# A change to a kernel

A Trainium2 kernel in raw Bass. Each change is traced through the code before it is run; then its result is given, and at the end why.

## The inputs

The reference program's inputs, by name, type and shape:

~~~text
x: float32 [6250, 128]
src: int32 [200000]
dst: int32 [200000]
edge_weight: float32 [200000]
L0_gnn_enc_w1: float32 [16, 4]
L0_gnn_enc_b1: float32 [16]
L0_gnn_enc_w2: float32 [8, 16]
L0_gnn_enc_b2: float32 [8]
L0_gnn_in_w: float32 [128, 128]
L0_gnn_in_b: float32 [128]
L0_gnn_lin_w1: float32 [128, 128]
L0_gnn_att_src1: float32 [8, 16]
L0_gnn_att_dst1: float32 [8, 16]
L0_gnn_att_edge1: float32 [8, 16]
L0_gnn_lin_edge_w1: float32 [128, 8]
L0_gnn_bias1: float32 [128]
L0_gnn_lin_w2: float32 [128, 128]
L0_gnn_att_src2: float32 [8, 16]
L0_gnn_att_dst2: float32 [8, 16]
L0_gnn_att_edge2: float32 [8, 16]
L0_gnn_lin_edge_w2: float32 [128, 8]
L0_gnn_bias2: float32 [128]
L0_gnn_g1: float32 [128]
L0_gnn_bn1: float32 [128]
L0_gnn_g2: float32 [128]
L0_gnn_bn2: float32 [128]
L0_gnn_jk_w: float32 [128, 384]
L0_gnn_jk_b: float32 [128]
L1_gnn_msg_w: float32 [256, 128]
L1_gnn_msg_b: float32 [128]
L1_gnn_msg_g: float32 [128]
L1_gnn_msg_beta: float32 [128]
L1_gnn_upd_w: float32 [256, 128]
L1_gnn_upd_b: float32 [128]
L1_gnn_upd_g: float32 [128]
L1_gnn_upd_beta: float32 [128]
L1_gnn_gate_w: float32 [128, 1]
L1_gnn_gate_b: float32 [1]
~~~

## The kernel

This version passes the check below. Parts that the changes do not touch are left out, as marked.

~~~python
import math
import concourse.bass as bass
from concourse import mybir
from contextlib import ExitStack, contextmanager
P = 128
N, E, F = 6250, 200000, 128
H, C = 8, 16
HID = 16
NB = -(-N // P)
NPAD = NB * P
LAST = N - (NB - 1) * P
TILES = -(-E // P)
G = 4
U = 4
AHEAD = 3
CH = P // H
HALF = P // 2
assert CH == G * U
SLOTS = -(-(TILES + NB - 1) // CH) * CH
# ... lines 20 to 35 left out
BIG = 1e30
EPS = 1e-5
SLOPE = 0.2
ROW1 = F + F + H + 1
ROW2 = F + H
DCOL1 = F + H + 2
AW = F + H + H + 1
REGION = -(-max(NB * ROW1, NW * WCOL) // 64) * 64
ARENA = 3 * REGION + 3480
# ... lines 45 to 47 left out
AX = mybir.AxisListType
ET = mybir.EngineType
class Relay:
    def __init__(self, sem, by=1):
        self.sem, self.by, self.n = sem, by, 0
    def after(self, *engines):
        for e in engines:
            if self.n:
                e.wait_ge(self.sem, self.n)
    def done(self, instruction):
        instruction.then_inc(self.sem, self.by)
        self.n += self.by
    def step(self, engine, emit):
        self.after(engine)
        self.done(emit())
class Build:
    def __init__(self, nc, ctx):
        self.nc, self.ctx, self.sems, self.used = nc, ctx, ctx, []
        self.pool, self.act, self.pe, self.dve, self.sp = nc.gpsimd, nc.scalar, nc.tensor, nc.vector, nc.sync
        self.arrived = [self.sem(f"rows_arrived{u}") for u in range(ROWS_MOST)]
# ... lines 68 to 70 left out
    def dram(self, name, shape, dt=fp32):
        return self.nc.dram_tensor(name, shape, dt, kind="Internal").ap()
    @contextmanager
    def phase(self):
        self.used = []
        with ExitStack() as self.sems:
            yield
            self.barrier()
            for s in self.used:
                self.pool.sem_clear(s)
        self.barrier()
    def sem(self, name):
# ... lines 83 to 85 left out
    def relay(self, name):
        return Relay(self.sem(name))
    def dmas(self, name):
        return Relay(self.sem(name), 16)
    def loop_wait(self, engine, sem, i, per, plus):
        engine.wait_ge(sem, i * per + plus)
    def barrier(self):
        self.nc.all_engine_barrier()
def table(region, width, at=0):
    return region[:, at:at + NB * width].rearrange("p (b w) -> p b w", w=width)
def rows(dram):
    return dram.rearrange("(b p) w -> p b w", p=P)
def constants(K):
    K.ident = K.sb("ident", [P, P])
    K.iota = K.sb("iota", [P, P])
    K.ones = K.sb("ones", [P, P])
    K.ident_bf = K.sb("ident_bf", [P, P], bf16)
    K.W2 = K.sb("W_node2", [P, F + 2 * H])
    K.JK = K.RA[:, 2 * NB * F:2 * NB * F + 3 * F].rearrange("p (s o) -> p s o", o=F)
    K.WM = K.sb("W_msg_upd", [P, 4, F])
# ... lines 106 to 108 left out
    K.vecs = K.sb("vectors", [P, len(names), F])
    K.vec = {n: K.vecs[:, k, :] for k, n in enumerate(names)}
    K.gate_b = K.sb("gate_b", [P, 1])
    K.Wbd = K.sb("enc_w1_diag", [4 * CH, 2, P])
    K.b1rep = K.sb("enc_b1_rep", [P, 1])
    K.Vbd = K.sb("edge_alpha_diag", [P, 2, 2, P])
    K.Vrep = K.sb("edge_alpha_rep", [P, 2, H])
    K.crow = K.sb("edge_alpha_const_row", [P, 2, H])
    K.to_right = K.sb("chunks_to_right", [P, H, CH + 1])
    K.to_left = K.sb("chunks_to_left", [P, H, CH + 1])
    K.carry = K.sb("last_chunk_to_carry", [P, H, CH + 1])
    K.SRC = K.sb("slot_src", [P, SLOTS + SRC_SPARE], i32)
    K.DL = K.sb("slot_local_dst", [P, SLOTS + SRC_SPARE], bf16)
    K.a_node = K.sb("a_src_a_dst", [P, NB, 2 * H])
    K.rows1, K.h0, K.h1 = K.dram("rows1", [NPAD, ROW1]), K.dram("h0", [NPAD, F]), K.dram("h1", [NPAD, F])
    K.rows2 = K.dram("rows2", [NPAD, ROW2])
def load(queue, relay, dst, src):
    relay.done(queue.dma_start(dst, src))
def column(vector):
    return vector.rearrange("(a f) -> a f", f=1)
def row_of(vector):
    return vector.rearrange("(a f) -> a f", a=1)
# ... lines 131 to 133 left out
        at = NB * DCOL1
        self.stage = R[:, at:at + NB * (ROW1 - F)].rearrange("p (b w) -> p b w", b=NB)
        at += NB * (ROW1 - F)
        self.h0 = table(R, F, at)
# ... lines 138 to 153 left out
        self.w1_rep = w[0:4 * CH, 830:830 + HID]
# ... lines 155 to 167 left out
        self.squares = p[:, 1300:1300 + P]
        self.minus_five = R[0:1, NB * DCOL1:NB * DCOL1 + H * P]
        assert at + 1440 <= 2 * REGION
        at = 2 * REGION + (NB + 1) * AW
# ... lines 172 to 176 left out
        self.x_T = R[:, at + 400:at + 400 + 6 * P].rearrange("p (u w) -> p u w", u=2)
# ... lines 178 to 180 left out
        self.step = R[0:1, at:at + VISITS].bitcast(i16)
# ... lines 182 to 186 left out
def prepare(K, D, edges):
    pool, pe, dve, sp, act, nc = K.pool, K.pe, K.dve, K.sp, K.act, K.nc
    T = Setup(K, edges)
    made, filled, cleared, copied_a = (K.relay(n) for n in ("const_made", "filled", "pass_cleared", "a_src_kept"))
    last_in, x_in, first_in, rows_in, rest_in = (K.dmas(n) for n in (
        "last_dst_in", "x_in", "first_weights_in", "edge_rows_kept", "weights_in"))
    block_out, block_back, keys_out, h0_out, sent, keys_first, ends_out, ends_in, links_out, wt_out = (K.dmas(n) for n in (
# ... lines 194 to 198 left out
    K.by_dst = table(K.RL, DCOL1)
    K.keys = K.dram("slot_keys", [2, (NW + 1) * CH * H * P])
    firsts, lasts = K.dram("chunk_firsts", [NW * CH + 2]), K.dram("chunk_lasts", [NW * CH + 2])
    K.links = K.dram("chunk_links", [NW, 4 * CH + 2])
    K.wt_dram = K.dram("slot_weight", [P, SLOTS])
# ... lines 204 to 206 left out
    K.slot_words, K.pair_words = slot_words[0:1, :].bitcast(i32), pair_words[0:1, :].bitcast(i32)
# ... lines 208 to 230 left out
    for to in (K.to_right, K.to_left, K.carry):
        cleared.done(pool.memset(to[:, :, :], 0.0))
    last_dst = D["dst"][0:FT * P].rearrange("(t e) -> t e", e=P)[:, P - 1:P]
    with nc.allow_non_contiguous_dma("one destination of every tile"):
        load(sp, last_in, T.lasts_i[:, 0:FT // P], last_dst[0:FT // P * P, :].rearrange("(c p) a -> p (c a)", p=P))
        load(sp, last_in, T.lasts_i[0:FT % P, FT // P:SC], last_dst[FT // P * P:FT, :])
    load_x(K, D, K.by_dst[:, :, 0:F], x_in)
    for a, flat in enumerate((D["src"], D["dst"], D["edge_weight"].bitcast(i32))):
        load(sp, rows_in, edge_rows[0:TILES - 1, a, :], flat[0:full].rearrange("(t e) -> t e", e=P))
        load(sp, rows_in, edge_rows[TILES - 1:TILES, a, 0:E - full], flat[full:E].rearrange("(t e) -> t e", t=1))
# ... lines 241 to 248 stand in the diff
    load(act, first_in, T.encb2, column(D["L0_gnn_enc_b2"]))
    load(act, first_in, K.vec["L0_gnn_in_b"], row_of(D["L0_gnn_in_b"]).broadcast_to([P, F]))
# ... lines 251 to 256 stand in the diff
    first_in.after(dve, pe)
    fold_attention(K, T, fold, 0, T.W1)
    last_in.after(dve)
    filled.after(dve)
    blocks_of_slots(K, T, place)
# ... lines 262 to 270 left out
        erows.done(pool.indirect_dma_start(out=T.erow_flat[:, c, :], out_offset=None,
                                           in_=edge_rows.rearrange("t a e -> t (a e)"),
                                           in_offset=bass.IndirectOffsetOnAxis(ap=T.tile_i[:, c:c + 1], axis=0)))
    K.arrived_before[ROWS_MOST - 1] += erows.n
    x_in.after(pe, act)
    filled.after(pe)
    fold.after(pe)
# ... lines 278 to 292 stand in the diff
    copied_a.done(pool.tensor_copy(K.a_node[:, :, 0:H], T.stage[:, :, F:F + H]))
    erows.after(act, dve, pe)
    multiplied.after(act)
    srcs.done(act.activation(T.srcf, T.erow[:, :, 0, :].bitcast(i32), ACT.Copy))
    turned = K.relay("slots_turned")
# ... lines 298 to 311 left out
    with nc.allow_non_contiguous_dma("both ends of every chunk, once"):
        for of, k, e in ((firsts, 0, 0), (lasts, 1, P - 1)):
            lanes = T.dstf[k * HALF:(k + 1) * HALF, :, e:e + 1]
            load(sp, ends_out, of[1:1 + whole * HALF].rearrange("(c m a) -> m c a", m=HALF, a=1), lanes[:, 0:whole, :])
            load(sp, ends_out, column(of[1 + whole * HALF:1 + whole * HALF + left]), lanes[0:left, whole, :])
            for k1 in range(2):
                load(sp, ends_out, of[1 + (NW - 1) * CH:1 + NW * CH].rearrange("(m k a) -> m k a", k=2, a=1)[:, k1, :],
# ... lines 319 to 325 stand in the diff
    srcs.after(pe)
    slot_columns(K, turned, wts, T.WT, T.erow[:, :, 2, :], act, 8)
    h0_out.after(sp)
    wts.after(sp)
    load(sp, wt_out, K.wt_dram, T.WT)
# ... lines 331 to 333 left out
    cleared.after(dve)
    place.after(pe)
    fold_rest(K, T, fold)
    ends_in.after(dve)
    h0_out.after(dve)
# ... lines 339 to 345 stand in the diff
    for relay in (made, filled, cleared, fold, place, srcs, words, wts, turned, evacuated, copied, squared, multiplied, copied_a,
                  links_out, wt_out, sent, h0_out, keys_first):
        relay.after(pe, act, dve, sp)
def attention_weights(K, T, D, queue, relay, l, W):
    load(queue, relay, W[:, 0:F], D[f"L0_gnn_lin_w{l}_T"])
    load(queue, relay, T.lin[:, l - 1, :], D[f"L0_gnn_lin_w{l}"])
    load(queue, relay, T.edge[:, l - 1, :], D[f"L0_gnn_lin_edge_w{l}"])
    for k, what in enumerate(("src", "dst", "edge")):
        load(queue, relay, T.att_col[:, 3 * (l - 1) + k:3 * (l - 1) + k + 1],
             D[f"L0_gnn_att_{what}{l}"].rearrange("h (c a) -> (h c) a", a=1))
def keep_keys(K, T, relay, c):
    sp, whole = K.sp, SLOTS // P
# ... lines 358 to 370 left out
def blocks_of_slots(K, T, place):
# ... lines 372 to 380 left out
    for c in range(SC):
        place.step(dve, lambda: dve.tensor_scalar(T.junk, T.thresh, T.sidx[:, c:c + 1], 0.0, ALU.is_le, ALU.add,
                                                  accum_out=T.blk[:, c:c + 1]))
# ... lines 384 to 388 left out
def node_rows(K, T, sent, h0_out):
    pe, act, dve, sp = K.pe, K.act, K.dve, K.sp
    turned, copied, multiplied, evacuated, squared = (K.relay("nodes_" + x) for x in (
        "turned", "copied", "multiplied", "evacuated", "squared"))
    groups = [range(b, min(b + 3, NB)) for b in range(0, NB, 3)]
    def turn(g):
        n = len(groups[g])
        if g >= 2:
            pe.wait_ge(copied.sem, g - 1)
# ... lines 398 to 400 left out
        act.wait_ge(turned.sem, g + 1)
        if g >= 2:
            act.wait_ge(multiplied.sem, g - 1)
        copied.done(act.activation(T.x_T[:, g % 2, 0:n * P], K.ps[:, g % 2, 0:n * P], ACT.Copy))
    turn(0)
    for g, blocks in enumerate(groups):
        if g + 1 < len(groups):
            turn(g + 1)
        n, b0 = len(blocks), blocks[0]
        out = K.ps[:, 2 + 3 * (g % 2):2 + 3 * (g % 2) + n, 0:F + 2 * H + F]
        pe.wait_ge(copied.sem, g + 1)
        if g >= 2:
            pe.wait_ge(evacuated.sem, g - 1)
        for j in range(n):
            last = pe.matmul(out[:, j, :], T.x_T[:, g % 2, j * P:(j + 1) * P], T.W1, start=True, stop=True)
        multiplied.done(last)
        for b in blocks:
            squared.step(act, lambda: act.activation(T.squares, K.by_dst[:, b, 0:F], ACT.Square,
                                                     accum_out=T.stage[:, b, F + H:F + H + 1]))
# ... lines 420 to 426 stand in the diff
        evacuated.done(dve.tensor_tensor(T.h0[:, b0:b0 + n, :], out[:, :, F + 2 * H:],
                                         K.vec["L0_gnn_in_b"].unsqueeze(1).broadcast_to([P, n, F]), ALU.add))
        if g % 4 == 3 or g == len(groups) - 1:
            a, z = groups[g // 4 * 4][0], blocks[-1] + 1
            evacuated.after(sp)
# ... lines 432 to 462 left out
    pe, dve, ps = K.pe, K.dve, K.ps
# ... lines 464 to 478 left out
def fold_rest(K, T, fold):
    pe, dve, ps = K.pe, K.dve, K.ps
# ... lines 481 to 500 left out
    fold.done(dve.tensor_reduce(means[:, 4:5], K.vec["L1_gnn_msg_b"], AX.X, ALU.add))
    fold.done(dve.tensor_reduce(means[:, 5:6], K.vec["L1_gnn_upd_b"], AX.X, ALU.add))
# ... lines 503 to 512 left out
    for l in (0, 1):
        for q in (0, 1):
            half = K.Vbd[:, l, q, q * (P // 2):(q + 1) * (P // 2)].rearrange("p (d h) -> p d h", h=H)
# ... lines 516 to 518 left out
    dve, sp = K.dve, K.sp
    s = K.relay("links_steps")
    w1 = CH + 1
    k0, after, lasts, previous = (T.ends[:, k, :] for k in range(4))
    goes, goes_on, whole, both = (T.ends[:, k, :] for k in range(4, 8))
# ... lines 524 to 537 left out
def project(K, name, sources, width, evacuate):
    pe, act, dve = K.pe, K.act, K.dve
    transposed, copied = K.relay(name + "_transposed"), K.relay(name + "_copied")
    multiplied, evacuated = K.relay(name + "_multiplied"), K.relay(name + "_evacuated")
    units = [(b, k) for b in range(NB) for k in range(len(sources))]
    def transpose(q):
        b, k = units[q]
        if q >= 2:
            pe.wait_ge(copied.sem, q - 1)
        transposed.done(pe.transpose(K.ps[:, q % 2, 0:P], sources[k][0][:, b, :], K.ident[:, :]))
        act.wait_ge(transposed.sem, q + 1)
        if q >= 2:
            act.wait_ge(multiplied.sem, q - 1)
        copied.done(act.activation(K.xT[:, q % 2, :], K.ps[:, q % 2, 0:P], ACT.Copy))
    transpose(0)
    for q, (b, k) in enumerate(units):
        if q + 1 < len(units):
            transpose(q + 1)
        pe.wait_ge(copied.sem, q + 1)
        if k == 0 and b >= 2:
            pe.wait_ge(evacuated.sem, b - 1)
        multiplied.done(pe.matmul(K.ps[:, 2 + b % 2, 0:width], K.xT[:, q % 2, :], sources[k][1],
                                  start=k == 0, stop=k == len(sources) - 1))
        if k == len(sources) - 1:
            dve.wait_ge(multiplied.sem, q + 1)
            evacuated.done(evacuate(b, K.ps[:, 2 + b % 2, 0:width]))
def load_x(K, D, out, relay):
    cut = (NB - 1) * P
    relay.done(K.sp.dma_start(out[:, 0:NB - 1, :], D["x"][0:cut, :].rearrange("(b p) w -> p b w", p=P)))
    relay.done(K.sp.dma_start(out[0:LAST, NB - 1, :], D["x"][cut:N, :]))
class Event:
    def __init__(self, K, name):
        self.K, self.sems = K, [K.sem(f"{name}{u}") for u in range(U)]
        for sem in self.sems:
            K.dve.sem_inc(sem, 1)
# ... lines 573 to 578 left out
        self.K, self.sems, self.each, self.before = K, sems, 16 * each, before
# ... lines 580 to 589 left out
        self.K, self.source, self.buffer, self.freed = K, source, buffer, freed
# ... lines 591 to 594 left out
        K, pool = self.K, self.K.pool
# ... lines 596 to 603 left out
    def __init__(self, K, name, onehot, onehotT, psT, used, weighted=None, scattered=None):
        self.K, self.onehot, self.onehotT, self.psT = K, onehot, onehotT, psT
        self.used, self.weighted, self.scattered = used, weighted, scattered
        self.made, self.transposed, self.out = (Event(K, f"{name}_onehot_{x}") for x in ("made", "transposed", "transposed_out"))
        self.weights_in = Event(K, name + "_onehot_weighted") if weighted is not None else None
    def make(self, i, v):
        K, dve = self.K, self.K.dve
# ... lines 611 to 617 left out
        K, act = self.K, self.K.act
# ... lines 619 to 624 left out
    def transpose(self, i, v):
        K, pe, act = self.K, self.K.pe, self.K.act
        self.made.wait(pe, i, v)
        self.out.wait(pe, i, v - 1)
        for j in range(G):
            last = pe.transpose(self.psT[v % 2][:, j, :], self.onehot[:, v % U, j, :], K.ident_bf[:, :])
        last.then_inc(self.transposed.at(v), 1)
        self.transposed.wait(act, i, v)
        self.used.wait(act, i, v - U)
        act.activation(self.onehotT[:, v % U, :, :], self.psT[v % 2], ACT.Copy).then_inc(self.out.at(v), 1)
# ... lines 635 to 646 left out
    _, values = K.nc.values_load_multi_w_load_instructions(words[0:1, first:first + count], engines=[kind],
                                                           skip_runtime_bounds_check_because=WITHIN)
# ... lines 649 to 655 left out
        self.K, self.spans = K, [list(s) for s in spans]
# ... lines 657 to 674 left out
        self.K, self.first = K, first
        self.row = ROW1 if first else ROW2
        self.dcol, self.d0 = (DCOL1, F) if first else (H, 0)
        self.xs0, self.as0 = (F, 2 * F) if first else (0, F)
        self.rows = 5 if first else 20
        acc0 = 2 * REGION
        spans = [(NB * DCOL1 if first else 0, acc0), (acc0 + (NB + 1) * AW, ARENA)]
        small = Arena(K, [ARENA - 1568, ARENA])
# ... lines 683 to 693 left out
        self.acc = K.RF[:, 0:(NB + 1) * AW].rearrange("p (b w) -> p b w", w=AW)
        K.acc = self.acc[:, 0:NB, :]
        self.rowbuf = A.take(self.rows, G, self.row)
        self.xs = A.take(16, G, F) if first else None
# ... lines 698 to 705 left out
        self.raw, self.L, self.T = A.take(WCOL), A.take(WCOL), A.take(WCOL)
# ... lines 707 to 714 left out
        ps = K.ps
# ... lines 716 to 726 left out
        self.made, self.transposed, self.turned, self.selected = event("made"), event("transposed"), event("turned"), event("selected")
        self.consumed, self.xs_copied, self.cast, self.columns = event("consumed"), event("xs_copied"), event("cast"), event("columns")
        self.weighted, self.scattered, self.added, self.rescaled = event("weighted"), event("scattered"), event("added"), event("rescaled")
# ... lines 730 to 733 left out
        self.lowered, self.topped, self.expd, self.refd = event("lowered"), event("topped"), event("expd"), event("refd")
# ... lines 735 to 738 left out
        self.kept = [K.sem(f"{n}edge2_kept{u}") for u in range(2)]
        self.each = 48 if first else 64
        self.before = list(K.arrived_before)
# ... lines 742 to 760 left out
    pool, K = E.K.pool, E.K
# ... lines 762 to 774 left out
    sp, K = E.K.sp, E.K
# ... lines 776 to 956 left out
def edge_act_softmax(E, z, p):
# ... lines 958 to 963 left out
    if p == 1 and E.first:
        act.wait_ge(E.hid, z + 1)
        for q in range(2):
            last = act.activation(E.hidden[:, q, 0:w], E.s1[:, q * WCOL:q * WCOL + w], ACT.Relu,
                                  bias=K.b1rep[:, 0:1], accum_out=K.hidden_sums[:, q, z:z + 1])
        last.then_inc(E.hid_out, 1)
    if p == 2 and E.first:
# ... lines 971 to 975 left out
        act.activation(E.e2[:, b, 0:w], E.s0[:, 0:w], ACT.Copy).then_inc(E.e2_out, 1)
    if p == 3:
# ... lines 978 to 980 left out
        act.activation(E.spread, breaks.unsqueeze(2).broadcast_to([1, 2, H, CH + 1]), ACT.Copy).then_inc(E.spread_out, 1)
    if p == 5:
        act.wait_ge(E.lowered, z + 1)
        act.activation(E.L[:, 0:w], E.L[:, 0:w], ACT.Exp).then_inc(E.expd, 1)
# ... lines 985 to 991 left out
    if p == 7 and z:
        act.wait_ge(E.diffed, z)
        act.activation(E.f, E.f, ACT.Exp).then_inc(E.f_out, 1)
def edge_dve(E):
    dve, K = E.K.dve, E.K
    for t in range(-3, VISITS + 18):
# ... lines 998 to 1000 left out
        if 0 <= u < VISITS:
            z, q = u // SPAN, u % SPAN
            w = E.w_ps[:, 0:slots_each(z) * P].rearrange("p (s h) -> p s h", h=H)[:, q * G:q * G + G, :]
            if E.first:
                dve.wait_ge(E.xs_copied, u + 1)
                xs = E.xs[:, u % 16, :, :]
            else:
                xs = E.rowbuf[:, u % E.rows, :, 0:F]
            dve.wait_ge(E.w_in, z + 1)
            at_least(dve, E.scattered, 2 * (u - 1))
            by_head = lambda x: x.rearrange("p g (h c) -> p g h c", c=C)
# ... lines 1012 to 1015 left out
        if 0 <= v < VISITS:
            at_least(dve, E.cast, v - ONEHOTS + 1)
            dve.tensor_tensor(E.onehot[:, v % ONEHOTS, :, :], E.iota.unsqueeze(1).broadcast_to([P, G, P]),
                              K.DL[:, v * G:v * G + G].unsqueeze(2).broadcast_to([P, G, P]), ALU.is_equal
                              ).then_inc(E.made, 1)
# ... lines 1021 to 1051 left out
def edge_rescale(E, u, block):
    dve, z = E.K.dve, u // SPAN
    dve.wait_ge(E.rescale_mm, z)
    dve.wait_ge(E.added, 2 * u)
    row = E.acc[:, bass.ds(block, 1), :].rearrange("p b w -> p (b w)")
    message = row[:, 0:F].rearrange("p (h c) -> p h c", c=C)
    dve.scalar_tensor_tensor(message, E.s1[:, 0:H].unsqueeze(2).broadcast_to([P, H, C]), 1.0, message, ALU.add, ALU.mult)
    dve.scalar_tensor_tensor(row[:, F:F + H], E.s1[:, 0:H], 1.0, row[:, F:F + H], ALU.add, ALU.mult).then_inc(E.rescaled, 1)
    dve.wait_ge(E.rescaled, z)
def edge_add(E, u, k, block):
# ... lines 1062 to 1064 left out
    row = E.acc[:, bass.ds(block, 2), :].rearrange("p b w -> p (b w)")
    dve.tensor_tensor(row, row, E.psB(k), ALU.add).then_inc(E.added, 1)
def edge_dve_softmax(E, z, p):
# ... lines 1068 to 1072 left out
    if p == 2:
# ... lines 1074 to 1077 left out
        dve.tensor_scalar(in_first, keys, keys[:, 0:1], -BIG, ALU.not_equal, ALU.mult).then_inc(E.marked, 1)
        dve.tensor_scalar(in_last, keys, keys[:, w - 1:w], -BIG, ALU.not_equal, ALU.mult).then_inc(E.marked, 1)
        dve.wait_ge(E.marked, 4 * z + 1)
        dve.tensor_scalar(starts[:, 1:w], ends[:, 0:w - 1], -BIG, None, ALU.mult).then_inc(E.marked, 1)
    if p == 3:
# ... lines 1083 to 1090 left out
        dve.scalar_tensor_tensor(L, raw, SLOPE, raw, ALU.mult, ALU.max).then_inc(E.leaked, 1)
        dve.wait_ge(E.leaked, z + 1)
        dve.tensor_tensor_scan(out=M, data0=starts, data1=L, initial=-BIG, op0=ALU.add, op1=ALU.max).then_inc(E.scanned, 1)
# ... lines 1094 to 1096 left out
    if p == 4:
# ... lines 1098 to 1101 left out
        dve.tensor_tensor_scan(out=flat(E.chain), data0=flat(E.spread), data1=E.s1[0:1, 0:2 * H * (CH + 1)],
                               initial=-BIG, op0=ALU.add, op1=ALU.max).then_inc(E.chained, 1)
        dve.wait_ge(E.chained, z + 1)
        got = E.chain[:, :, :, 0:CH].rearrange("a q h c -> a q c h")
# ... lines 1106 to 1109 left out
    if p == 5:
# ... lines 1111 to 1118 left out
        dve.tensor_tensor(L, L, M, ALU.subtract).then_inc(E.lowered, 1)
        at_least(dve, E.wt, z)
        dve.tensor_tensor(T, M, ends, ALU.mult).then_inc(E.topped, 1)
    if p == 7 and z:
        dve.wait_ge(E.refd, z)
        at_least(dve, E.rescale_mm, z - 1)
        dve.tensor_tensor(E.f, E.link[:, 0, 0, :], E.s1[0:1, 0:H], ALU.subtract).then_inc(E.diffed, 1)
# ... lines 1126 to 1142 left out
    edge_side_loads(E)
    edge_pe(E)
    edge_act(E)
    edge_dve(E)
def first_pass(K, D):
    E = Pass(K, 1)
# ... lines 1149 to 1155 stand in the diff
class Adder:
    def __init__(self, K, name, acc, psum, scattered, parts, span=1):
        self.K, self.acc, self.psum, self.scattered, self.parts, self.span = K, acc, psum, scattered, parts, span
        self.added = [Event(K, f"{name}_added{j}_") for j in range(parts)]
    def emit(self, i, v, j, block):
        dve = self.K.dve
        if j == 0:
            self.scattered.wait(dve, i, v)
        self.added[j - 1].wait(dve, i, v if j else v - 1)
        row = self.acc[:, bass.ds(block, self.span), :].rearrange("p b w -> p (b w)")
        dve.tensor_tensor(row, row, self.psum(v, j), ALU.add).then_inc(self.added[j].at(v), 1)
class Sheet:
# ... lines 1168 to 1171 left out
    def after(self, *engines):
        for r in [self.s] + self.runs:
            r.after(*engines)
    def step(self, engine, emit):
        self.after(engine)
        self.s.done(emit())
# ... lines 1178 to 1182 left out
    def tt(self, out, a, b, op):
        self.each(self.K.dve, lambda e, o, x, y: e.tensor_tensor(o, x, y, op), out, a, b,
                  last=self.K.pool if op in (ALU.add, ALU.subtract, ALU.mult) else None)
    def ts(self, out, a, x, y, op0, op1=None):
        self.each(self.K.dve, lambda e, o, i: e.tensor_scalar(o, i, x, y, op0, op1) if op1 is not None
                  else e.tensor_scalar(o, i, x, None, op0), out, a)
    def stt(self, out, a, x, b, op0, op1):
        self.each(self.K.dve, lambda e, o, i, y: e.scalar_tensor_tensor(o, i, x, y, op0, op1), out, a, b)
    def sum(self, out, a):
        self.each(self.K.dve, lambda e, o, i: e.tensor_reduce(o, i, AX.X, ALU.add), out, a)
    def copy(self, out, a):
        self.each(self.K.dve, lambda e, o, i: e.tensor_copy(o, i), out, a)
    def act(self, out, a, func, **kw):
        self.each(self.K.act, lambda e, o, i: e.activation(o, i, func, **kw), out, a)
    def reciprocal(self, out, a):
        self.each(self.K.dve, lambda e, o, i: e.reciprocal(o, i), out, a)
# ... lines 1199 to 1212 left out
    def layernorm(self, x, tmp, small, g=None, b=None):
        self.center(x, small)
        self.scale_rows(x, tmp, small, g, b)
def wide(small):
    return small.unsqueeze(2).broadcast_to([P, NB, F])
def by_column(vector):
# ... lines 1219 to 1299 stand in the diff
    dve, sp = K.dve, K.sp
    K.x1, K.prow = K.dram("x1", [NPAD, F]), K.dram("msg_rows", [NPAD, 3 * F], bf16)
    h0, h1 = table(K.RA, F), table(K.RA, F, NB * F)
    h2, x1 = table(K.RL, F), table(K.RL, F, NB * F)
    xin, tmp = table(K.RF, F), table(K.RF, F, NB * F)
    row = K.node_small[:, 0, :]
# ... lines 1306 to 1308 left out
    K.barrier()
    S.tt(x1, x1, by_column(K.vec["L0_gnn_jk_b"]), ALU.add)
    S.layernorm(x1, tmp, row)
    K.barrier()
    d.done(sp.dma_start(rows(K.x1), x1))
    pt, qt = table(K.RA, F), table(K.RL, F)
    def evacuate(b, ps):
        dve.tensor_copy(pt[:, b, :], ps[:, 0:F])
        return dve.tensor_tensor(qt[:, b, :], ps[:, F:2 * F], K.vec["L1_gnn_msg_b"], ALU.add)
    project(K, "msg", [(x1, K.WM[:, 0:2, :].rearrange("p s o -> p (s o)"))], 2 * F, evacuate)
    K.barrier()
# ... lines 1320 to 1328 left out
    K.barrier()
def message_pass(K):
# ... lines 1331 to 1337 left out
    squares = K.RL[:, 9300:9300 + U * G].rearrange("p (u g) -> p u g", u=U)
    rstd = K.RL[:, 9400:9400 + U * G].rearrange("p (u g) -> p u g", u=U)
# ... lines 1340 to 1342 left out
    summed, squared, rooted, inverted, scaled, ready, scattered = (
        Event(K, "message_" + x) for x in ("summed", "squared", "rooted", "inverted", "scaled", "ready", "scattered"))
    gather = Gather(K, "message", K.prow, rowbuf, [summed], 2)
    ones = OneHots(K, "message", onehot, onehotT, psT, summed, onehotW, scattered)
# ... lines 1347 to 1358 left out
    K.barrier()
    def sums(i, v, blocks):
        b = v % U
        gather.emit(i, v)
        ones.out.wait(pe, i, v)
# ... lines 1364 to 1371 left out
        last.then_inc(summed.at(v), 1)
        summed.wait(act, i, v)
# ... lines 1374 to 1376 left out
        last.then_inc(squared.at(v), 1)
        squared.wait(act, i, v)
        act.activation(rstd[:, b, :], squares[:, b, :], ACT.Sqrt, bias=eps, scale=1.0 / F).then_inc(rooted.at(v), 1)
    def scales(i, v, between):
        b = v % U
        rooted.wait(dve, i, v)
        dve.reciprocal(rstd[:, b, :], rstd[:, b, :]).then_inc(inverted.at(v), 1)
# ... lines 1384 to 1408 left out
    for i in range(TURNS):
        for v in range(U):
# ... lines 1411 to 1419 left out
            ones.weights_in.wait(pe, i, v)
            adder.added[-1].wait(pe, i, v - 1)
# ... lines 1422 to 1428 left out
def update(K, D, out):
    dve, sp, pe, pool = K.dve, K.sp, K.pe, K.pool
    acc = K.acc
    x1, msg = table(K.RA, F), table(K.RA, F, NB * F)
    new, tmp = table(K.RL, F), table(K.RL, F, NB * F)
    S, d = Sheet(K, "update"), K.dmas("update_dma")
    row, gate = K.node_small[:, 0, :], K.node_small[:, 1, :]
# ... lines 1436 to 1447 left out
    K.barrier()
# ... lines 1449 to 1464 left out
def graph_layers(nc, D, out):
    with ExitStack() as ctx:
# ... lines 1467 to 1470 left out
        K.ps = ctx.enter_context(nc.psum_tensor("psum", [P, 8, 512], fp32))
# ... lines 1472 to 1476 left out
        K.hidden_mean = K.sb("hidden_mean", [P, P])
        K.loop_edge = K.sb("loop_edge", [P, 2, H])
        K.edge2 = K.dram("edge_alpha2", [NW, P, WCOL])
        def run(stage, *args):
            with K.phase():
# ... lines 1482 to 1490 stand in the diff
def kernel(**inputs):
    import numpy as _np
    import concourse.bacc as _bacc
    from concourse import mybir as _mybir
    from concourse.bass_utils import run_bass_kernel_spmd as _run
# ... lines 1496 to 1501 left out
    arrays, D = {}, {}
    for name, a in given.items():
# ... lines 1504 to 1507 left out
        D[name] = nc.dram_tensor("in_" + name, a.shape, _mybir.dt.from_np(a.dtype), kind="ExternalInput").ap()
# ... lines 1509 to 1512 left out
~~~

## The check

Each version is built for the chip and then run in the instruction-level simulator with its race detector on. The run must end, and the outputs must be finite and agree with the reference within bounds. A version can fail by a data race, a semaphore race, a deadlock, NaN or inf, wrong values, a read of memory that it has not written, or a refusal by the build. The simulator fills memory that was never written with NaN and refuses most reads of bytes that still belong to an earlier tile.

## Change 1, to the kernel above

~~~diff
--- before.py
+++ after.py
@@ -241,8 +241,10 @@
     if E - full < P:
         load(sp, rows_in, edge_rows[TILES - 1:TILES, :, E - full:P], T.pad[0:1, :, E - full:P])
     load(sp, rows_in, edge_rows[TILES:EROWS, :, :], T.pad[1:EROWS - TILES + 1, :, :])
-    load(sp, sent, K.rows1[N:NPAD, 0:F], K.by_dst[LAST:P, NB - 1, 0:F])
-    load(sp, sent, K.rows1[0:N, 0:F], D["x"])
+    for c in range(CH):
+        load(sp, rest_in, T.w1_rep[4 * c:4 * c + 4, :], D["L0_gnn_enc_w1_T"])
+    for c in range(CH // 2):
+        load(sp, rest_in, K.b1rep[HID * c:HID * c + HID, :], column(D["L0_gnn_enc_b1"]))
     attention_weights(K, T, D, act, first_in, 1, T.W1)
     load(act, first_in, T.W1[:, F + 2 * H:], D["L0_gnn_in_w_T"])
     load(act, first_in, T.encw2, D["L0_gnn_enc_w2"])
@@ -251,6 +253,13 @@
     load(act, keys_first, row_of(K.keys[0, NW * CH * H * P:NW * CH * H * P + H * P]), T.minus_five)
     load(act, keys_first, row_of(lasts[0:1]), T.minus_five[:, 0:1])
     load(act, keys_first, row_of(firsts[NW * CH + 1:]), T.minus_five[:, 0:1])
+    for n in ("L0_gnn_bias1", "L1_gnn_msg_b", "L1_gnn_upd_b"):
+        load(act, first_in if n == "L0_gnn_bias1" else rest_in, K.vec[n], row_of(D[n]).broadcast_to([P, F]))
+    load(act, rest_in, K.WM[:, 0:2, :], D["L1_gnn_msg_w"].rearrange("(s f) o -> f s o", s=2))
+    load(act, rest_in, K.WM[:, 2:4, :], D["L1_gnn_upd_w"].rearrange("(s f) o -> f s o", s=2))
+    attention_weights(K, T, D, act, rest_in, 2, K.W2)
+    load(act, sent, K.rows1[N:NPAD, 0:F], K.by_dst[LAST:P, NB - 1, 0:F])
+    load(act, sent, K.rows1[0:N, 0:F], D["x"])
     made.after(dve, pe)
     fold.done(dve.tensor_copy(K.ident_bf[:, :], K.ident[:, :]))
     fold.done(dve.tensor_reduce(T.group, K.ident[:, :].rearrange("p (h c) -> p h c", c=C), AX.X, ALU.add))
@@ -278,15 +287,6 @@
     keys_first.after(dve, act)
     evacuated, copied, squared, multiplied = node_rows(K, T, sent, h0_out)
     rows_in.after(act)
-    attention_weights(K, T, D, sp, rest_in, 2, K.W2)
-    for c in range(CH):
-        load(sp, rest_in, T.w1_rep[4 * c:4 * c + 4, :], D["L0_gnn_enc_w1_T"])
-    load(sp, rest_in, K.WM[:, 0:2, :], D["L1_gnn_msg_w"].rearrange("(s f) o -> f s o", s=2))
-    load(sp, rest_in, K.WM[:, 2:4, :], D["L1_gnn_upd_w"].rearrange("(s f) o -> f s o", s=2))
-    for n in ("L1_gnn_msg_b", "L1_gnn_upd_b"):
-        load(sp, rest_in, K.vec[n], row_of(D[n]).broadcast_to([P, F]))
-    for c in range(CH // 2):
-        load(sp, rest_in, K.b1rep[HID * c:HID * c + HID, :], column(D["L0_gnn_enc_b1"]))
     evacuated.after(pe, pool)
     copied.after(pe)
     squared.after(pool)
@@ -319,7 +319,6 @@
                      T.dstf[k1 * HALF + left:k1 * HALF + left + singles // 2, whole, e:e + 1])
     keep_keys(K, T, keys_first, 0)
     ends_out.after(sp)
-    keys_first.after(sp)
     Q = NW * CH
     for k, of in enumerate((firsts[1:Q + 1], firsts[2:Q + 2], lasts[1:Q + 1], lasts[0:Q])):
         load(sp, ends_in, T.ends[:, k, :], of.rearrange("(z c) -> z c", c=CH))
@@ -339,7 +338,7 @@
     wts.after(dve)
     chunk_links(K, T, links_out)
     for n in K.vec:
-        if n not in ("L0_gnn_in_b", "L1_gnn_msg_b", "L1_gnn_upd_b"):
+        if n not in ("L0_gnn_in_b", "L0_gnn_bias1", "L1_gnn_msg_b", "L1_gnn_upd_b"):
             load(sp, rest_in, K.vec[n], row_of(D[n]).broadcast_to([P, F]))
     load(sp, rest_in, K.gate_b[:, :], row_of(D["L1_gnn_gate_b"]).broadcast_to([P, 1]))
     edges.keys_rest, edges.rest_in, edges.setup = keys_out, rest_in, T
@@ -420,7 +419,9 @@
         squared.step(act, lambda: act.activation(K.by_dst[:, b0:b0 + n, F + H:F + H + 1], T.stage[:, b0:b0 + n, F + H:F + H + 1],
                                                  ACT.Copy))
         dve.wait_ge(multiplied.sem, g + 1)
-        dve.tensor_copy(T.stage[:, b0:b0 + n, 0:F + H], out[:, :, 0:F + H])
+        dve.tensor_tensor(T.stage[:, b0:b0 + n, 0:F], out[:, :, 0:F], K.vec["L0_gnn_bias1"].unsqueeze(1).broadcast_to([P, n, F]),
+                          ALU.add)
+        dve.tensor_copy(T.stage[:, b0:b0 + n, F:F + H], out[:, :, F:F + H])
         const = K.crow[:, 0, :].unsqueeze(1).broadcast_to([P, n, H])
         dve.tensor_tensor(K.by_dst[:, b0:b0 + n, F:F + H], out[:, :, F + H:F + 2 * H], const, ALU.add)
         dve.tensor_tensor(K.a_node[:, b0:b0 + n, H:2 * H], out[:, :, F + H:F + 2 * H], const, ALU.add)
@@ -1149,7 +1150,9 @@
     clear_first(E)
     prepare(K, D, E)
     edge_pass(E)
-def second_pass(K):
+def second_pass(K, D):
+    rstd, mean = attend(K, 1, D)
+    second_rows(K, rstd, mean)
     E = Pass(K, 2)
     clear_first(E)
     edge_pass(E)
@@ -1219,81 +1222,166 @@
     return vector.unsqueeze(1).broadcast_to([P, NB, F])
 def heads(x):
     return x.unsqueeze(3).broadcast_to([P, NB, H, C])
-def attention_out(K, layer, D):
-    dve, act, sp, pe, pool = K.dve, K.act, K.sp, K.pe, K.pool
-    S, d = Sheet(K, f"attend{layer}"), K.dmas(f"attend{layer}_dma")
-    acc = K.acc
-    xs, out = table(K.RA, F), table(K.RL, F)
-    res, tmp = table(K.RA, F, NB * F), table(K.RL, F, NB * F)
-    small = K.RF[:, NB * AW:NB * AW + 6 * NB * H].rearrange("p (k b h) -> p k b h", k=6, h=H)
-    self_logit, m_edge, m_all, w_edge, w_self, den = (small[:, k, :, :] for k in range(6))
-    row = K.node_small[:, 0, :]
+CHUNK = 4
+CHUNKS = [(b, min(b + CHUNK, NB)) for b in range(0, NB, CHUNK)]
+LOADS = [(b, min(b + 4 * CHUNK, NB)) for b in range(0, NB, 4 * CHUNK)]
+def loop_edges(K, s):
+    dve, act, pe, hs = K.dve, K.act, K.pe, K.hidden_total
+    s.step(dve, lambda: dve.tensor_reduce(hs[:, 0:2], K.hidden_sums[:, :, :], AX.X, ALU.add))
+    s.step(act, lambda: act.activation(hs[:, 2:3], K.b1rep[:, 0:1], ACT.Relu))
+    s.step(dve, lambda: dve.tensor_scalar(hs[:, 2:3], hs[:, 2:3], -float(SLOTS * P - E) / CH, None, ALU.mult))
+    s.step(dve, lambda: dve.tensor_scalar(hs[:, 3:4], hs[:, 0:1], hs[:, 1:2], None, ALU.add))
+    s.step(dve, lambda: dve.tensor_scalar(hs[:, 3:4], hs[:, 3:4], hs[:, 2:3], hs[:, 2:3], ALU.add, ALU.add))
+    s.step(dve, lambda: dve.tensor_scalar(hs[:, 3:4], hs[:, 3:4], 1.0 / E, None, ALU.mult))
+    s.step(dve, lambda: dve.tensor_copy(K.hidden_mean[:, :], hs[:, 3:4].broadcast_to([P, P])))
+    s.step(pe, lambda: pe.matmul(K.ps[:, 0, 0:2 * H], K.hidden_mean[:, :],
+                                 K.Vrep[:, :, :].rearrange("p l h -> p (l h)"), start=True, stop=True))
+    s.step(dve, lambda: dve.tensor_copy(K.loop_edge[:, :, :], K.ps[:, 0, 0:2 * H].rearrange("p (l h) -> p l h", h=H)))
+    s.done(dve.tensor_copy(K.count[:, :], K.acc[:, :, AW - 1]))
+def edge_and_self(K, layer, s, small):
+    dve, act, acc = K.dve, K.act, K.acc
+    self_logit, m_edge, m_all, w_edge, w_self, den = small
+    none = K.node_small[:, 1, :]
+    loop_edge = K.loop_edge[:, layer - 1, :].unsqueeze(1).broadcast_to([P, NB, H])
+    s.done(dve.tensor_tensor(self_logit, K.a_node[:, :, 0:H], K.a_node[:, :, H:2 * H], ALU.add))
+    s.step(dve, lambda: dve.tensor_scalar(none, K.count[:, :], 0.5, -BIG, ALU.is_lt, ALU.mult))
+    s.done(dve.tensor_tensor(self_logit, self_logit, loop_edge, ALU.add))
+    s.step(dve, lambda: dve.tensor_tensor(m_edge, acc[:, :, F + H:F + 2 * H], none.unsqueeze(2).broadcast_to([P, NB, H]), ALU.add))
+    s.done(dve.scalar_tensor_tensor(self_logit, self_logit, SLOPE, self_logit, ALU.mult, ALU.max))
+    s.step(dve, lambda: dve.tensor_tensor(m_all, m_edge, self_logit, ALU.max))
+    s.step(dve, lambda: dve.tensor_tensor(w_edge, m_edge, m_all, ALU.subtract))
+    s.step(act, lambda: act.activation(w_edge, w_edge, ACT.Exp))
+    s.done(dve.tensor_tensor(w_self, self_logit, m_all, ALU.subtract))
+    s.step(act, lambda: act.activation(w_self, w_self, ACT.Exp))
+    s.step(dve, lambda: dve.tensor_tensor(den, acc[:, :, F:F + H], w_edge, ALU.mult))
+    s.step(dve, lambda: dve.tensor_tensor(den, den, w_self, ALU.add))
+    s.step(dve, lambda: dve.tensor_scalar(den, den, 1e-16, None, ALU.add))
+    s.step(dve, lambda: dve.reciprocal(den, den))
+    s.step(dve, lambda: dve.tensor_tensor(w_edge, w_edge, den, ALU.mult))
+    s.done(dve.tensor_tensor(w_self, w_self, den, ALU.mult))
+def attend(K, layer, D):
+    dve, act, sp = K.dve, K.act, K.sp
+    acc, n = K.acc, f"attend{layer}_"
+    xs, res = table(K.RA, F), table(K.RA, F, NB * F)
+    out, tmp = table(K.RL, F), table(K.RL, F, NB * F)
+    at = (NB + 1) * AW
+    small = [K.RF[:, at + k * NB * H:at + (k + 1) * NB * H].rearrange("p (b h) -> p b h", h=H) for k in range(6)]
+    sums, minus_mean, squares, rstd = (K.RF[:, at + 6 * NB * H + k * NB:at + 6 * NB * H + (k + 1) * NB] for k in range(4))
+    s, parts_in = K.relay(n + "small"), [K.dmas(f"{n}part_in{k}") for k in range(len(LOADS))]
+    weighed, summed, expd, elu, moved, centred, squared = (K.relay(n + x) for x in (
+        "weighed", "summed", "expd", "elu", "added", "centred", "squared"))
+    for (a, z), part_in in zip(LOADS, parts_in):
+        load(sp, part_in, xs[:, a:z, :], rows(K.rows1)[:, a:z, F:2 * F] if layer == 1 else rows(K.rows2)[:, a:z, 0:F])
+        load(sp, part_in, res[:, a:z, :], rows(K.h0 if layer == 1 else K.h1)[:, a:z, :])
     if layer == 1:
-        d.done(sp.dma_start(xs, rows(K.rows1)[:, :, F:2 * F]))
-        d.done(sp.dma_start(res, rows(K.h0)))
-        hs = K.hidden_total
-        S.step(dve, lambda: dve.tensor_reduce(hs[:, 0:2], K.hidden_sums[:, :, :], AX.X, ALU.add))
-        S.step(act, lambda: act.activation(hs[:, 2:3], K.b1rep[:, 0:1], ACT.Relu))
-        S.step(dve, lambda: dve.tensor_scalar(hs[:, 2:3], hs[:, 2:3], -float(SLOTS * P - E) / CH, None, ALU.mult))
-        S.step(dve, lambda: dve.tensor_scalar(hs[:, 3:4], hs[:, 0:1], hs[:, 1:2], None, ALU.add))
-        S.step(dve, lambda: dve.tensor_scalar(hs[:, 3:4], hs[:, 3:4], hs[:, 2:3], hs[:, 2:3], ALU.add, ALU.add))
-        S.step(dve, lambda: dve.tensor_scalar(hs[:, 3:4], hs[:, 3:4], 1.0 / E, None, ALU.mult))
-        S.step(dve, lambda: dve.tensor_copy(K.hidden_mean[:, :], hs[:, 3:4].broadcast_to([P, P])))
-        S.step(pe, lambda: pe.matmul(K.ps[:, 0, 0:2 * H], K.hidden_mean[:, :],
-                                     K.Vrep[:, :, :].rearrange("p l h -> p (l h)"), start=True, stop=True))
-        S.step(dve, lambda: dve.tensor_copy(K.loop_edge[:, :, :], K.ps[:, 0, 0:2 * H].rearrange("p (l h) -> p l h", h=H)))
-        S.copy(K.count[:, :], acc[:, :, AW - 1])
-    else:
-        d.done(sp.dma_start(xs, rows(K.rows2)[:, :, 0:F]))
-        d.done(sp.dma_start(res, rows(K.h1)))
-    S.tt(self_logit, K.a_node[:, :, 0:H], K.a_node[:, :, H:2 * H], ALU.add)
-    S.tt(self_logit, self_logit, K.loop_edge[:, layer - 1, :].unsqueeze(1).broadcast_to([P, NB, H]), ALU.add)
-    S.stt(self_logit, self_logit, SLOPE, self_logit, ALU.mult, ALU.max)
-    none = K.node_small[:, 1, :]
-    S.ts(none, K.count[:, :], 0.5, -BIG, ALU.is_lt, ALU.mult)
-    S.tt(m_edge, acc[:, :, F + H:F + 2 * H], none.unsqueeze(2).broadcast_to([P, NB, H]), ALU.add)
-    S.tt(m_all, m_edge, self_logit, ALU.max)
-    S.tt(w_edge, m_edge, m_all, ALU.subtract)
-    S.act(w_edge, w_edge, ACT.Exp)
-    S.tt(w_self, self_logit, m_all, ALU.subtract)
-    S.act(w_self, w_self, ACT.Exp)
-    S.tt(den, acc[:, :, F:F + H], w_edge, ALU.mult)
-    S.tt(den, den, w_self, ALU.add)
-    S.ts(den, den, 1e-16, None, ALU.add)
-    S.reciprocal(den, den)
-    S.tt(w_edge, w_edge, den, ALU.mult)
-    S.tt(w_self, w_self, den, ALU.mult)
+        loop_edges(K, s)
+    edge_and_self(K, layer, s, small)
+    s.after(dve)
+    w_edge, w_self = small[3], small[4]
     by_head = lambda t: t.rearrange("p b (h c) -> p b h c", c=C)
-    S.tt(by_head(out), by_head(acc[:, :, 0:F]), heads(w_edge), ALU.mult)
-    d.after(dve, pool)
-    S.tt(by_head(xs), by_head(xs), heads(w_self), ALU.mult)
-    S.tt(out, out, xs, ALU.add)
-    if layer == 2:
-        x = table(K.RF, F)
-        S.step(pool, lambda: pool.memset(x[:, NB - 1, :], 0.0))
-        S.after(sp)
-        d.done(sp.dma_start(xs, rows(K.h0)))
-        d.done(sp.dma_start(K.JK, D["L0_gnn_jk_w_T"].rearrange("(s f) o -> f s o", s=3)))
-        load_x(K, D, x, d)
-    S.tt(out, out, by_column(K.vec[f"L0_gnn_bias{layer}"]), ALU.add)
-    S.act(tmp, out, ACT.Relu, scale=-1.0)
-    S.act(tmp, tmp, ACT.Exp, scale=-1.0)
-    S.act(out, out, ACT.Relu)
-    S.stt(out, tmp, -1.0, out, ALU.add, ALU.add)
-    S.tt(out, out, res, ALU.add)
-    S.layernorm(out, tmp, row, K.vec[f"L0_gnn_g{layer}"], K.vec[f"L0_gnn_bn{layer}"])
-    K.barrier()
-    if layer == 1:
-        d.done(sp.dma_start(rows(K.h1), out))
-        stage = table(K.RF, ROW2)
-        def evacuate(b, ps):
-            dve.tensor_copy(stage[:, b, :], ps[:, 0:ROW2])
-            dve.tensor_copy(K.a_node[:, b, 0:H], ps[:, F:F + H])
-            return dve.tensor_tensor(K.a_node[:, b, H:2 * H], ps[:, F + H:F + 2 * H], K.crow[:, 1, :], ALU.add)
-        project(K, "second", [(out, K.W2[:, :])], F + 2 * H, evacuate)
-        K.barrier()
-        d.done(sp.dma_start(rows(K.rows2), stage))
-        d.after(sp, pool)
+    wide_head = lambda t, a, z: t[:, a:z, :].unsqueeze(3).broadcast_to([P, z - a, H, C])
+    for step in range(len(CHUNKS) + 1):
+        if step < len(CHUNKS):
+            a, z = CHUNKS[step]
+            weighed.done(dve.tensor_tensor(by_head(out[:, a:z, :]), by_head(acc[:, a:z, 0:F]), wide_head(w_edge, a, z), ALU.mult))
+            parts_in[step // 4].after(dve)
+            weighed.done(dve.tensor_tensor(by_head(xs[:, a:z, :]), by_head(xs[:, a:z, :]), wide_head(w_self, a, z), ALU.mult))
+            weighed.after(dve)
+            summed.done(dve.tensor_tensor(out[:, a:z, :], out[:, a:z, :], xs[:, a:z, :], ALU.add))
+            summed.after(act)
+            expd.done(act.activation(tmp[:, a:z, :], out[:, a:z, :], ACT.Relu, scale=-1.0))
+            expd.step(act, lambda: act.activation(tmp[:, a:z, :], tmp[:, a:z, :], ACT.Exp, scale=-1.0))
+        if step:
+            a, z = CHUNKS[step - 1]
+            dve.wait_ge(expd.sem, 2 * step)
+            elu.done(dve.scalar_tensor_tensor(out[:, a:z, :], tmp[:, a:z, :], -1.0, out[:, a:z, :], ALU.add, ALU.max))
+            elu.after(dve)
+            for b in range(a, z):
+                moved.done(dve.tensor_tensor_reduce(out=out[:, b, :], in0=out[:, b, :], in1=res[:, b, :], scale=1.0, scalar=0.0,
+                                                    op0=ALU.add, op1=ALU.add, accum_out=sums[:, b:b + 1]))
+            moved.after(dve)
+            centred.done(dve.tensor_scalar(minus_mean[:, a:z], sums[:, a:z], -1.0 / F, None, ALU.mult))
+            centred.after(act)
+            for b in range(a, z):
+                squared.done(act.activation(tmp[:, b, :], out[:, b, :], ACT.Square, bias=minus_mean[:, b:b + 1],
+                                            accum_out=squares[:, b:b + 1]))
+    squared.after(dve)
+    s.step(dve, lambda: dve.tensor_scalar(squares, squares, 1.0 / F, EPS, ALU.mult, ALU.add))
+    s.step(act, lambda: act.activation(squares, squares, ACT.Sqrt))
+    s.step(dve, lambda: dve.reciprocal(rstd, squares))
+    s.after(dve, sp, K.pe)
+    return rstd, minus_mean
+def normalise(K, x, a, z, minus_mean, rstd, g, b, half, normed):
+    dve = K.dve
+    for k in range(a, z):
+        half.done(dve.scalar_tensor_tensor(x[:, k, :], x[:, k, :], minus_mean[:, k:k + 1], g, ALU.add, ALU.mult))
+    half.after(dve)
+    for k in range(a, z):
+        normed.done(dve.scalar_tensor_tensor(x[:, k, :], x[:, k, :], rstd[:, k:k + 1], b, ALU.mult, ALU.add))
+def second_rows(K, rstd, minus_mean):
+    pe, act, dve, sp, pool = K.pe, K.act, K.dve, K.sp, K.pool
+    h1, stage = table(K.RL, F), table(K.RF, ROW2)
+    x_T = K.RA[:, NB * F:NB * F + 2 * CHUNK * P].rearrange("p (u w) -> p u w", u=2)
+    out_at = []
+    half, normed, turned, copied, multiplied, out_rows = (K.relay("second_" + x) for x in (
+        "half", "normed", "turned", "copied", "multiplied", "rows_out"))
+    kept, sent = K.dmas("h1_kept"), K.dmas("rows2_kept")
+    bias = K.vec["L0_gnn_bias2"][0:1, :]
+    for step in range(len(CHUNKS) + 1):
+        if step < len(CHUNKS):
+            a, z = CHUNKS[step]
+            w = (z - a) * P
+            normalise(K, h1, a, z, minus_mean, rstd, K.vec["L0_gnn_g1"], K.vec["L0_gnn_bn1"], half, normed)
+            normed.after(pe)
+            if step >= 2:
+                pe.wait_ge(copied.sem, step - 1)
+            for b in range(a, z):
+                last = pe.transpose(K.ps[:, step % 2, (b - a) * P:(b - a + 1) * P], h1[:, b, :], K.ident[:, :])
+            turned.done(last)
+            turned.after(act)
+            if step >= 2:
+                act.wait_ge(multiplied.sem, step - 1)
+            copied.done(act.activation(x_T[:, step % 2, 0:w], K.ps[:, step % 2, 0:w], ACT.Copy))
+        if step:
+            c = step - 1
+            a, z = CHUNKS[c]
+            bank = 2 + 2 * (c % 2)
+            pe.wait_ge(copied.sem, c + 1)
+            if c >= 2:
+                pe.wait_ge(out_rows.sem, out_at[c - 2])
+            for j in range(z - a):
+                to = K.ps[:, bank + j // 2, j % 2 * 144:j % 2 * 144 + 144]
+                pe.matmul(to, x_T[:, c % 2, j * P:(j + 1) * P], K.W2[:, :], start=True, stop=False, skip_group_check=True)
+                pe.matmul(to[:, 0:F], K.ones[0:1, :], bias, start=False, stop=False, skip_group_check=True)
+                last = pe.matmul(to[:, F + H:F + 2 * H], K.ones[0:1, :], K.crow[0:1, 1, :], start=False, stop=True, skip_group_check=True)
+            multiplied.done(last)
+            multiplied.after(act)
+            for j in range(0, z - a, 2):
+                n, b = min(2, z - a - j), a + j
+                got = K.ps[:, bank + j // 2, 0:n * 144].rearrange("p (n w) -> p n w", n=n)
+                out_rows.done(act.activation(stage[:, b:b + n, :], got[:, :, 0:ROW2], ACT.Copy))
+                out_rows.done(act.activation(K.a_node[:, b:b + n, :], got[:, :, F:F + 2 * H], ACT.Copy))
+            out_at.append(out_rows.n)
+            if c % 4 == 3 or c == len(CHUNKS) - 1:
+                a = CHUNKS[c // 4 * 4][0]
+                out_rows.after(sp)
+                load(sp, sent, rows(K.rows2)[:, a:z, :], stage[:, a:z, :])
+    normed.after(sp)
+    load(sp, kept, rows(K.h1), h1)
+    for relay in (half, normed, turned, copied, multiplied, out_rows, kept, sent):
+        relay.after(pool, dve, act, pe, sp)
+def second_nodes(K, D):
+    dve, sp, pool = K.dve, K.sp, K.pool
+    rstd, minus_mean = attend(K, 2, D)
+    h2, h0, x = table(K.RL, F), table(K.RA, F), table(K.RF, F)
+    half, normed, made, d = K.relay("h2_half"), K.relay("h2_normed"), K.relay("x_padded"), K.dmas("jump_loads")
+    load(sp, d, h0, rows(K.h0))
+    load(sp, d, K.JK, D["L0_gnn_jk_w_T"].rearrange("(s f) o -> f s o", s=3))
+    for a, z in CHUNKS:
+        normalise(K, h2, a, z, minus_mean, rstd, K.vec["L0_gnn_g2"], K.vec["L0_gnn_bn2"], half, normed)
+    made.done(dve.memset(x[:, NB - 1, :], 0.0))
+    made.after(sp)
+    load_x(K, D, x, d)
     d.after(sp)
     K.barrier()
 def jump(K):
@@ -1482,9 +1570,8 @@
                 stage(K, *args)
         constants(K)
         run(first_pass, D)
-        run(attention_out, 1, D)
-        run(second_pass)
-        run(attention_out, 2, D)
+        run(second_pass, D)
+        run(second_nodes, D)
         run(jump)
         run(message_pass)
         run(update, D, out)
~~~

### Trace

1. Hunks in order.
- H1: the `w1_rep` and `b1rep` loads (`rest_in`, SP) move early; the two `rows1` x-column stores leave SP.
- H2: on ACT: `bias1` (`first_in`), `msg_b`, `upd_b`, `WM`, layer-2 weights (`rest_in`), and the two `rows1` stores (`sent`), one reading `K.by_dst[LAST:P, NB - 1, 0:F]`.
- H3: the late SP `rest_in` loads are removed.
- H4: `keys_first.after(sp)` is removed before the `ends_in` loads.
- H5: `bias1` leaves the late vector loop.
- H6: `node_rows` adds `bias1` into `T.stage[..., 0:F]`; three DVE reads of PSUM become four or more.
- H7: `second_pass` runs `attend(1)` and `second_rows` before `Pass(K, 2)`.
- H8: `attention_out` is replaced by `loop_edges`, `edge_and_self`, `attend`, `normalise`, `second_rows`, `second_nodes`; PSUM banks 0 to 5.
- H9: phase list.

2. H4. Written early on ACT: `load(act, keys_first, row_of(lasts[0:1]), ...)` and `firsts[NW * CH + 1:]`. Read on SP: `firsts[2:Q + 2]` and `lasts[0:Q]` with Q = NW*CH, so both pad elements are read. Does SP still wait for those writes? The printed waits are `keys_first.after(dve, act)` before `node_rows` and `ends_out.after(sp)`. In `node_rows` the DVE, after that wait, increments `evacuated`, and `evacuated.after(sp)` runs at g = 3, 7, 11, 15, 16. SP therefore stands behind the three early DMAs through the DVE. At that point `keys_first` has n = 48 from those three DMAs, the full count. `keep_keys(K, T, keys_first, 0)` adds later increments for `K.keys`; the `ends_in` loads do not read `K.keys`, and the closing loop waits on `keys_first` for pe, act, dve, sp. The body of `keep_keys` is left out. The chain through `evacuated` closes this.

3. H2, the pad store. `K.by_dst[LAST:P, NB - 1, 0:F]` is partitions 106 to 127 of block 48 (NB = 49, LAST = 6250 − 6144 = 106). `load_x` writes only `out[0:LAST, NB - 1, :]`, so these rows come from an earlier fill in lines 208 to 230, left out. The printed waits on `filled` are `filled.after(dve)` and `filled.after(pe)`; SP read `T.pad` and this same region, so any SP wait lies in the left-out lines. Does ACT wait for the fill before issuing the DMA? The printed ACT stream before it holds only `load` calls: no `wait_ge`. ACT does read `T.minus_five` as a DMA source earlier in the passing code, which also needs a writer, so a wait on ACT may exist in the left-out lines; whether it covers the `by_dst` fill is not printed. ACT's printed wait `x_in.after(pe, act)` comes later. The Trainium skill, "DMA: Bandwidth & Descriptors", states that semaphore waits happen on the issuing sequencer, so SP's waits do not carry over to ACT. Possible race, not shown closed and not shown open.

4. H1/H2, early `rest_in` loads. `K.b1rep`, `K.WM`, `K.W2`, `K.vec` are own SBUF tensors; `T.w1_rep`, `T.lin[:, 1]`, `T.edge[:, 1]` are arena views. The final wait before `fold_rest` is left out; the loads remain earlier in program order, so `rest_in.n` still counts them. `bias1` joins `first_in` before `first_in.after(dve, pe)`, which closes the new DVE read in H6.

5. H6, meaning. xs now carries `bias1`; the weights sum to den/(den+1e-16), so the bias passes through once. For layer 2 the bias matmul goes into `to[:, 0:F]`. `L0_gnn_bias2` loads on `rest_in` at the end of `prepare`, a phase earlier. `evacuated` still sits on the last DVE read of `out`.

6. `edge_and_self`: pattern `done` without wait, then `step`. Let n be the count on entry.
- `s.done(self_logit = a+b)` n+1, reads `a_node`, earlier phase.
- `s.step(none)` waits n+1; for layer 1 this includes the `K.count` copy.
- `s.done(self_logit += loop_edge)`: behind the wait for n+1, sound. Gives n+3.
- `s.step(m_edge)` waits n+3. n+4.
- `s.done(leaky)` behind n+3. n+5; `m_all` waits n+5; `w_edge` subtract waits n+6, gives n+7.
- `s.step(act, Exp w_edge)` waits n+7, increments to n+8.
- `s.done(dve w_self = self_logit - m_all)` has no wait and increments the same semaphore, concurrently with ACT. Data: it sits behind DVE's wait n+6, sound.
- `s.step(act, Exp w_self)` waits n+9, needing both.
Is ACT's wait for n+7 ambiguous? The value n+7 is reached by the `w_edge` subtract, but the DVE's `w_self` subtract follows on the same queue without waiting for it; same engine, and the Trainium skill, "PSUM — Partial Sum Buffer", gives the VectorE queue as strict FIFO. The value n+8 is reached by either ACT or DVE, but no wait names n+8. The next waits are n+9, n+10 onward, all full counts. No wait can be met by different increments.
- End: `w_edge *= den` waits for the reciprocal; `w_self *= den` stands behind that wait; `s.after(dve)` closes.

7. `attend`. CHUNKS: 13, (0,4)…(48,49). LOADS: (0,16),(16,32),(32,48),(48,49); step 12 gives index 3. Each has its own semaphore, wait 32. Small area: at = 50·145 = 7250, plus 6·392 + 4·49 = 9798, under REGION ≥ 49·265 = 12985. `dve.wait_ge(expd.sem, 2 * step)`: step 1 waits 2, step 13 waits 26 = total. ACT's Relu reads `out` chunk before DVE rewrites it: covered by that wait. Square writes `tmp` after `centred`, behind `elu`. ELU as max(exp(min(x,0))−1, x): x>0 gives x; x<0 gives exp(x)−1 ≥ x. Correct. `tensor_tensor_reduce` writes an accumulator by a second instruction; the Trainium skill does not say how the builder attaches the increment.

8. `second_rows`. `stage` = RF words 0 to 49·136 = 6664, below `minus_mean`/`rstd` at 9602+. It overwrites `acc` after PE's `normed` wait, behind all DVE reads. `x_T` overlays `res` words 6272 to 7296; ACT writes after `turned`, behind DVE's `moved`. Bank 0 transpose follows `s.after(..., pe)`. PSUM groups: j=0 starts bank 2 columns 0:144, adds bias and `crow`, ends; j=1 starts at 144:288, clears bits only, data of j=0 stays. Only ACT reads these banks. `out_at`: 4, 8, …, 48, 50; c=2 waits 4. `a_node` write follows DVE's reads through `normed`. `K.ps[...]` reuse at step 2 waits `copied` 1. Stores wait `out_rows`; the closing loop gathers all engines before `clear_first`.

9. `second_nodes`. SP loads `h0` over `xs` after `s.after(dve, sp, pe)`. `K.JK` at RA 12544 to 12928, free. `x` = RF 0 to 6272 overlays `acc`, last read in `attend`; memset on DVE stands behind later waits, and `made.after(sp)` orders `load_x`. x ends below the statistics at 9602. `normed` is never waited on explicitly; `K.barrier()` follows, and the phase clears it after a barrier.

10. Weighing. No fault is certain from printed lines. The removed `keys_first.after(sp)` is replaced by `keys_first.after(dve, act)` plus `evacuated.after(sp)` for the elements read; this is the riskiest changed access with a printed closing line. The pad store moved to ACT in step 3 has no printed wait, but the deciding lines are left out, and ACT already reads a filled source there. Semaphore count in the merged phase cannot be summed. The forecast is a pass, with a data race on the pad rows as the main alternative.

Verdict before the run: it passes the check (chance of passing: 57 in 100).

### Result

The version passed the check. It also gave the right result on a Trainium2 chip.

## Why change 1 passed

A near version failed with a data race:

~~~text
PsumBankConflict: PSUM bank conflict (core 0): Activation READ(psum) and the earlier DVE READ(psum) both use PSUM bank 2, partitions 0-31, and nothing orders them: the earlier instruction is DVE instruction #7356 and engine Activation is only synchronized with DVE instructions through #7354.
Prior Instruction I-71759 : DVE TensorTensor out=[dt.float32@a_src_a_dst_set+8:[[784, 128], [16, 2], [1, 8]]] in=[dt.float32@psum_set+1160:[[4096, 128], [144, 2], [1, 8]], dt.float32@edge_alpha_const_row_set+8:[[16, 128], [0, 2], [1, 8]]] op=AluOpType.add  update:S[second_nodes_out]++1
[cut]
~~~

From that version to this one (the hunks that bear on the fault; 2 others are left out):

~~~diff
--- before.py
+++ after.py
@@ -1349,20 +1349,18 @@
             pe.wait_ge(copied.sem, c + 1)
             if c >= 2:
-                pe.wait_ge(out_rows.sem, out_at[c - 2][0])
-                pe.wait_ge(out_nodes.sem, out_at[c - 2][1])
+                pe.wait_ge(out_rows.sem, out_at[c - 2])
             for j in range(z - a):
                 to = K.ps[:, bank + j // 2, j % 2 * 144:j % 2 * 144 + 144]
                 pe.matmul(to, x_T[:, c % 2, j * P:(j + 1) * P], K.W2[:, :], start=True, stop=False, skip_group_check=True)
-                last = pe.matmul(to[:, 0:F], K.ones[0:1, :], bias, start=False, stop=True, skip_group_check=True)
+                pe.matmul(to[:, 0:F], K.ones[0:1, :], bias, start=False, stop=False, skip_group_check=True)
+                last = pe.matmul(to[:, F + H:F + 2 * H], K.ones[0:1, :], K.crow[0:1, 1, :], start=False, stop=True, skip_group_check=True)
             multiplied.done(last)
-            multiplied.after(act, dve)
+            multiplied.after(act)
             for j in range(0, z - a, 2):
                 n, b = min(2, z - a - j), a + j
                 got = K.ps[:, bank + j // 2, 0:n * 144].rearrange("p (n w) -> p n w", n=n)
                 out_rows.done(act.activation(stage[:, b:b + n, :], got[:, :, 0:ROW2], ACT.Copy))
-                out_nodes.done(dve.tensor_copy(K.a_node[:, b:b + n, 0:H], got[:, :, F:F + H]))
-                out_nodes.done(dve.tensor_tensor(K.a_node[:, b:b + n, H:2 * H], got[:, :, F + H:F + 2 * H],
-                                                 K.crow[:, 1, :].unsqueeze(1).broadcast_to([P, n, H]), ALU.add))
-            out_at.append((out_rows.n, out_nodes.n))
+                out_rows.done(act.activation(K.a_node[:, b:b + n, :], got[:, :, F:F + 2 * H], ACT.Copy))
+            out_at.append(out_rows.n)
             if c % 4 == 3 or c == len(CHUNKS) - 1:
                 a = CHUNKS[c // 4 * 4][0]
~~~

The most exposed place is the PSUM evacuation in `second_rows`. The Trainium skill, "PSUM — Partial Sum Buffer", states that two engines on one bank × quadrant at once collide, read against read included, even at disjoint columns.

The near version released two readers with `multiplied.after(act, dve)` and nothing between them. Its message fits the removed `dve.tensor_tensor` into `K.a_node[:, b:b + n, H:2 * H]`. Offset 1160 = 2·512 + 136, which is bank 2 at column `F + H`; `[144, 2]` is a pair of blocks; `second_nodes_out` is the removed relay. The ScalarE side is cut; it is likely the `stage` copy from the same `got`. Message and skill page agree.

This version adds `K.crow[0:1, 1, :]` by a third matmul and copies `K.a_node` on `act`. After `multiplied.after(act)`, banks 2 to 5 have one reading engine, and `pe.wait_ge(out_rows.sem, out_at[c - 2])` orders their reuse. The old `attention_out` was safe because its `evacuate` read banks 2 and 3 on `dve` only, while `act` read banks 0 and 1.

Two groups share a bank safely: the j=0 group ends before the j=1 `start=True`, which by the same page clears bits, not data. The chip run gave the right result.

The trace in hindsight. Step 8 decided it with "Only ACT reads these banks", though it cited no rule, and step 10 named the `keys_first` wait as riskiest instead.

Step 1 is false at "three DVE reads of PSUM become four or more": with the `evacuated` add into `T.h0`, four become five. Step 3 is also incomplete where it lists the printed waits on `filled`: the closing loop of `prepare` waits on it too, for all four engines, but that comes after the store and does not order it.

Step 3 (pad rows stored from ACT) and step 4 (the wait on `rest_in` before `fold_rest`) rested on left-out lines. The race detector reported neither, so both doubts close for the check; the ordering lines remain unprinted. The doubts in step 7 (increment of `tensor_tensor_reduce`) and step 10 (semaphore count) also close: the build and the run succeeded.

To carry over. When a change rewrites the evacuation of a matmul result, list the engines that read each PSUM bank. ScalarE and VectorE released by the same wait collide on one bank × quadrant even when both only read, so the bank × quadrant needs one reading engine or a wait between the two.
